# A change to a kernel

A Trainium2 kernel in raw Bass. Each change is traced through the code before it is run; then its result is given, and at the end why.

## The inputs

From the reference program:

~~~python
kernel_name = 'mk_rec_standalone_d1_rec_r8_9dac78'
~~~

The reference program's inputs, by name, type and shape:

~~~text
r_cont_feats: float32 [2048, 13]
r_cat_feats: int32 [2048, 26]
L0_rec_bias: float32 [1]
L0_rec_cat_t1: float32 [26, 12500]
L0_rec_cat_t2: float32 [26, 12500, 64]
L0_rec_cont_t1: float32 [13]
L0_rec_cont_t2: float32 [13, 64]
L0_rec_W1: float32 [2496, 1024]
L0_rec_b1: float32 [1024]
L0_rec_g1: float32 [1024]
L0_rec_be1: float32 [1024]
L0_rec_W2: float32 [1024, 512]
L0_rec_b2: float32 [512]
L0_rec_g2: float32 [512]
L0_rec_be2: float32 [512]
L0_rec_W3: float32 [512, 1]
L0_rec_b3: float32 [1]
~~~

## The kernel

This version passes the check below.

~~~python
from contextlib import ExitStack
import concourse.bass as bass
from concourse import mybir
BATCH, CAT, CONT, VOCAB, DIM = 2048, 26, 13, 12500, 64
H1, H2 = 1024, 512
P = 128
EPS = 1e-5
TILES = BATCH // P
BT = 2
BLOCKS = TILES // BT
BC = BT * P
KT = CAT // 2
ROW = DIM + 1
PAIR = 2 * ROW
C1 = H1 // P
C2 = H2 // P
ACC_BANKS = C1 * BC // 512
TP = 3
CONT_KT = -(-CONT // 2)
NB2 = 512
LEAD = 2
ONE_AHEAD, CAUGHT_UP = 3, 7
AHEAD = 3
AHEAD_FIRST = 5
ADDED_BY_PE = 3
N2 = BATCH // NB2
EMPTY = 1
NORM_PARTS = [(0, 1), (1, 2), (2, 4), (4, 6), (6, 8)]
FM_STEPS = 7
ADDED_EARLY = 8
PAR = 2 * C1 + 4 * C2 + 2
CROWS = CONT + 1
def build(nc, table, cat, cont_t, cont_tab, cont_diag, w1, w2, b1_row, params, out):
    f32, f32r = mybir.dt.float32, mybir.dt.float32r
    i32, bf16 = mybir.dt.int32, mybir.dt.bfloat16
    ACT, ALU, AX = mybir.ActivationFunctionType, mybir.AluOpType, mybir.AxisListType
    ds = bass.ds
    base = -(-nc.sbuf_base // 32) * 32
    cursor = [base]
    def place(name, shape, dtype, size=4):
        n = size
        for d in shape[1:]:
            n *= d
        t = nc.alloc_sbuf_tensor_at(name, shape, dtype, offset=cursor[0])
        cursor[0] += -(-n // 32) * 32
        assert cursor[0] <= nc.sbuf_usable_end, (name, cursor[0])
        return t
    w1_at = cursor[0]
    w1_sb = place("w1_sb", [P, KT, H1], f32)
    h1 = place("h1", [P, C1, BATCH], f32)
    emb = place("emb", [P, BT, KT * PAIR], f32)
    x_sb = place("x_sb", [P, KT, BC], f32)
    w2raw = place("w2raw", [P, C1, H2], f32)
    w2hi = place("w2hi", [P, C1, H2], f32r)
    w2lo = place("w2lo", [P, C1, H2], f32r)
    m_sb = place("m_sb", [CROWS, H1], f32)
    cont_sb = place("cont_sb", [CROWS, BC], f32)
    cont_sq = place("cont_sq", [CONT, BC], f32)
    ctab = place("ctab", [CONT, ROW], f32)
    ctab_sq = place("ctab_sq", [CONT, DIM], f32)
    cnorm = place("cnorm", [CONT, 1], f32)
    diag = place("diag", [P, CONT_KT * CONT], f32)
    idx_all = place("idx_all", [P, (TILES + BT) * CAT], i32)
    idx_off = place("idx_off", [P, CAT], i32)
    idx_now = place("idx_now", [P, BT, CAT], i32)
    ident = place("ident", [P, P], f32)
    par = place("par", [P, PAR], f32)
    junk = place("junk", [P, P], bf16, 2)
    misc_sb = place("misc_sb", [P, BT, ROW + 1], f32)
    last_tot = place("last_tot", [P, BT, PAIR], f32)
    last_add = place("last_add", [P, BT, PAIR], f32)
    ssum = place("ssum", [P, BT, DIM], f32)
    ssum_sq = place("ssum_sq", [P, BT, DIM], f32)
    lin0 = place("lin0", [P, BT], f32)
    lin1 = place("lin1", [P, BT], f32)
    lin = place("lin", [P, TILES], f32)
    ssq = place("ssq", [P, TILES], f32)
    esq = place("esq", [P, TILES, KT], f32)
    eps = place("eps", [P, 1], f32)
    warm = place("warm", [P, 1], f32)
    stats1 = place("stats1", [P, C1, BLOCKS, 6], f32)
    mv1 = place("mv1", [P, C1, 2], f32)
    bn1 = place("bn1", [P, 5, C1], f32)
    kt_bytes = H1 * 4
    hhi = nc.alloc_sbuf_tensor_at("hhi", [P, C1, NB2], f32r, offset=w1_at)
    hlo = nc.alloc_sbuf_tensor_at("hlo", [P, C1, NB2], f32r, offset=w1_at + 4 * kt_bytes)
    hfull = nc.alloc_sbuf_tensor_at("hfull", [P, 2, NB2], f32, offset=w1_at + 8 * kt_bytes)
    cursor[0] = w1_at + 9 * kt_bytes
    esq_sum = place("esq_sum", [P, TILES], f32)
    fm_a = place("fm_a", [P, TILES], f32)
    fm_b = place("fm_b", [P, TILES], f32)
    fm = place("fm", [P, TILES], f32)
    stats2 = place("stats2", [P, C2, N2, 6], f32)
    mv2 = place("mv2", [P, C2, 2], f32)
    bn2 = place("bn2", [P, 6, C2], f32)
    prob = place("prob", [TILES, P, 2], f32)
    ones = place("ones", [P, 2 * TILES], f32)
    w3_last = place("w3_last", [P, 2 * TILES], f32)
    out_shift = place("out_shift", [P, 1], f32)
    raw = h1[:, :, :].rearrange("p c (s n) -> p (c s) n", n=H1)
    STD, RSTD, SCALE, MEAN_SCALE, SHIFT, MEAN = range(6)
    g1, be1 = (par[:, i * C1:(i + 1) * C1] for i in range(2))
    b2, g2, be2, w3 = (par[:, 2 * C1 + i * C2:2 * C1 + (i + 1) * C2] for i in range(4))
    bias_col, b3_col = par[:, PAR - 2:PAR - 1], par[:, PAR - 1:PAR]
    with ExitStack() as ctx:
        bank = [ctx.enter_context(nc.psum_tensor(f"bank{i}", [P, 512], f32)) for i in range(8)]
        acc = [bank[q // 2][:, q % 2 * BC:q % 2 * BC + BC] for q in (0, *range(2, C1), 1)]
        tp = [bank[ACC_BANKS + i][:, 0:BC] for i in range(TP)]
        z = bank[4][0:TILES, 0:P]
        misc = bank[ACC_BANKS][:, BC:BC + BT * 128].rearrange("p (j c) -> p j c", j=BT)
        tot = bank[ACC_BANKS + TP][:, 0:BT * PAIR].rearrange("p (j c) -> p j c", j=BT)
        def sem(name):
            return ctx.enter_context(nc.semaphore(name))
        idx_first, idx_in, par_in, diag_in, ctab_in = sem("idx_first"), sem("idx_in"), sem("par_in"), sem("diag_in"), sem("ctab_in")
        b1_in, cont_ones = sem("b1_in"), sem("cont_ones")
        wc_in = [sem(f"wc_in{j}") for j in range(CONT_KT)]
        w1_in = [sem(f"w1_in{k}") for k in range(KT)]
        cont_in = sem("cont_in")
        off_made, ident_zero, ident_made = sem("off_made"), sem("ident_zero"), sem("ident_made")
        idx_step = sem("idx_step")
        idx_ready = sem("idx_ready")
        gathered = [sem(f"gathered{k}") for k in range(KT)]
        slot_open = sem("slot_open")
        m_done, m_ready = sem("m_done"), sem("m_ready")
        cnorm_ready, cont_sq_ready, cont_used = sem("cnorm_ready"), sem("cont_sq_ready"), sem("cont_used")
        transposed, x_ready = sem("transposed"), sem("x_ready")
        acc_full, last_full = sem("acc_full"), sem("last_full")
        acc_free = [sem(f"acc_free{m}") for m in range(ACC_BANKS)]
        squared, summed = sem("squared"), sem("summed")
        misc_full, misc_read = sem("misc_full"), sem("misc_read")
        fm_step = sem("fm_step")
        stats1_done, mean1_ready = sem("stats1_done"), sem("mean1_ready")
        std1_ready, norm1_ready = sem("std1_ready"), sem("norm1_ready")
        norm_step = sem("norm_step")
        eps_ready = sem("eps_ready")
        w2_in, w2hi_ready, w2_ready = sem("w2_in"), sem("w2hi_ready"), sem("w2_ready")
        h_high, h_full, h_split = sem("h_high"), sem("h_full"), sem("h_split")
        h_used = [sem(f"h_used{k}") for k in range(C1 - 1)]
        acc2_full, acc2_free = sem("acc2_full"), sem("acc2_free")
        stats2_done, mean2_ready = sem("stats2_done"), sem("mean2_ready")
        std2_ready, norm2_ready = sem("std2_ready"), sem("norm2_ready")
        fin_step = sem("fin_step")
        out2_ready, u_ready = sem("out2_ready"), sem("u_ready")
        ones_ready, shift_ready = sem("ones_ready"), sem("shift_ready")
        strip_zero = sem("strip_zero")
        fm_ready, z_done, prob_ready, neg_ready = (
            sem("fm_ready"), sem("z_done"), sem("prob_ready"), sem("neg_ready"))
        out_done = sem("out_done")
        def x_done(b, k):
            return b * KT + (k + 1 + TP)
        def tp_free(b, k):
            if k >= TP:
                return x_done(b, k - TP)
            return b * KT + (k if k else TP)
        def bank2(n, m):
            return bank[(n + 1) % 2 * C2 + m][:, :]
        HELD = [(0, C1 - 1)] + [(2 * m - 1, 2 * m) for m in range(1, ACC_BANKS)]
        LAST_AT = [0, 1, 1, 2, 2, 3, 3, 4]
        W2_AT = {k: k - LEAD for k in range(LEAD, C1 + LEAD)}
        NEXT_AT = {1: 0, 3: 1}
        CLOSE = {1: (1, 2), 2: (2, 2), 3: (1, 2), 4: (1, 2), 5: (1, 2)}
        CLOSE.update({k: (3, 1) for k in (0, *range(6, KT))})
        block = ctx.enter_context(nc.Block())
        @block.sync
        def _(sp):
            first = BT * CAT
            sp.dma_start(idx_all[:, 0:first], cat[:, 0:first]).then_inc(idx_first, 16)
            sp.dma_start(idx_all[:, first:TILES * CAT], cat[:, first:]).then_inc(idx_in, 16)
            rows = w1[CAT * DIM:, :]
            for j in range(CONT_KT):
                held = min(P, CONT * DIM - j * P)
                sp.dma_start(raw[0:held, j, :], rows[j * P:j * P + held, :]).then_inc(wc_in[j], 16)
            sp.wait_ge(cont_ones, 1)
            sp.dma_start(cont_sb[0:CONT, :], cont_t[:, 0:BC]).then_inc(cont_in, 16)
            for k in range(KT):
                sp.dma_start(w1_sb[:, k, :], w1[k * P:(k + 1) * P, :]).then_inc(w1_in[k], 16)
            with sp.Fori(1, BLOCKS) as b:
                sp.wait_ge(cont_used, b + EMPTY)
                sp.dma_start(cont_sb[0:CONT, :], cont_t[:, ds(b * BC, BC)]).then_inc(cont_in, 16)
            for k in range(C1):
                sp.dma_start(w2raw[:, k, :], w2[k * P:(k + 1) * P, :]).then_inc(w2_in, 16)
            sp.wait_ge(neg_ready, 1)
            sp.wait_ge(prob_ready, 1)
            sp.dma_start(out, prob[:, :, :].rearrange("p t c -> p (t c)")).then_inc(out_done, 16)
            sp.wait_ge(out_done, 16)
        @block.gpsimd
        def _(pool):
            nc.gpsimd.iota(idx_off[:, :], pattern=[[VOCAB, CAT]], base=0,
                           channel_multiplier=0).then_inc(off_made, 1)
            nc.gpsimd.memset(ident[:, :], 1.0).then_inc(ident_zero, 1)
            pool.wait_ge(ident_zero, 1)
            nc.gpsimd.affine_select(out=ident[:, :], in_=ident[:, :], compare_op=ALU.is_equal, fill=0.0,
                                    base=0, pattern=[[-1, P]], channel_multiplier=1).then_inc(ident_made, 1)
            def slot_rows(k, g):
                j, half = divmod(g, 2)
                at = k * PAIR + half * ROW
                f = 2 * k + half
                nc.gpsimd.indirect_dma_start(
                    out=emb[:, j, at:at + ROW], out_offset=None, in_=table,
                    in_offset=bass.IndirectOffsetOnAxis(ap=idx_now[:, j, f:f + 1], axis=0),
                ).then_inc(gathered[k], 16)
            def wait_transposed(b, k):
                pool.wait_ge(transposed, b * KT + (KT + k + 1))
            def gather(b, ahead, close):
                for k in range(KT):
                    wait_transposed(b, k - ahead)
                    pool.wait_ge(idx_ready, b * KT + (k + 1))
                    pool.sem_inc(slot_open, 1)
                    for g in range(2 * BT):
                        if k in close and close[k][0] == g:
                            wait_transposed(b, k - close[k][1])
                            pool.sem_inc(slot_open, 1)
                        slot_rows(k, g)
            gather(0, AHEAD_FIRST, {})
            with pool.Fori(1, BLOCKS - 1) as b:
                gather(b, AHEAD, CLOSE)
            gather(BLOCKS - 1, AHEAD, {})
        @block.scalar
        def _(act):
            act.dma_start(diag[:, :], cont_diag).then_inc(diag_in, 16)
            act.dma_start(ctab[:, :], cont_tab).then_inc(ctab_in, 16)
            act.dma_start(par[:, :], params).then_inc(par_in, 16)
            act.dma_start(m_sb[CONT:CROWS, :], b1_row).then_inc(b1_in, 16)
            for free in acc_free:
                act.sem_inc(free, EMPTY)
            act.sem_inc(squared, BT * KT)
            act.sem_inc(x_ready, TP)
            act.wait_ge(ctab_in, 16)
            nc.scalar.activation(ctab_sq[:, :], ctab[:, 0:DIM], ACT.Square,
                                 accum_out=cnorm[:, :]).then_inc(cnorm_ready, 1)
            act.wait_ge(m_done, 1)
            for half in range(2):
                nc.scalar.activation(m_sb[0:CONT, half * 512:(half + 1) * 512], bank[half][0:CONT, :],
                                     ACT.Copy).then_inc(m_ready, 1)
            act.wait_ge(par_in, 16)
            def x_copy(b, k):
                act.wait_ge(transposed, (b + 1) * KT + (k + 1))
                nc.scalar.activation(x_sb[:, k, :], tp[k % TP], ACT.Copy).then_inc(x_ready, 1)
            def square(b, k):
                act.wait_ge(gathered[k], 16 * 2 * BT * (b + 1))
                for j in range(BT):
                    act.wait_ge(squared, (b + 1) * (BT * KT) + (BT * k + j))
                    nc.scalar.activation(junk[:, :], emb[:, j, k * PAIR + 1:k * PAIR + 1 + P], ACT.Square,
                                         accum_out=esq[:, ds(b * BT + j, 1), k]).then_inc(squared, 1)
            def copy_sums(b, m):
                first, second = HELD[m]
                nc.scalar.activation(h1[:, first:second + 1:second - first, ds(b * BC, BC)],
                                     bank[m][:, :].rearrange("p (c n) -> p c n", n=BC),
                                     ACT.Copy).then_inc(acc_free[m], 1)
            def sums_out(b, m):
                act.wait_ge(acc_full, b * ACC_BANKS + (m + 1 + EMPTY))
                copy_sums(b, m)
            def last_sums_out(m):
                act.wait_ge(stats1_done, C1 * (BLOCKS - 1) + HELD[m][1] + 1)
                copy_sums(BLOCKS - 1, m)
            def cont_squares(b):
                act.wait_ge(cont_in, 16 * (b + 1))
                nc.scalar.activation(cont_sq[:, :], cont_sb[0:CONT, :], ACT.Square).then_inc(cont_sq_ready, 1)
            cont_squares(0)
            for k in range(LEAD):
                square(0, k)
                x_copy(0, k)
            with act.Fori(0, BLOCKS - 1) as b:
                for k in range(LEAD, KT):
                    square(b, k)
                    x_copy(b, k)
                    if k == KT // 2:
                        cont_squares(b + 1)
                for m in range(ACC_BANKS):
                    sums_out(b, m)
                    if m in NEXT_AT:
                        square(b + 1, NEXT_AT[m])
                        x_copy(b + 1, NEXT_AT[m])
            b = BLOCKS - 1
            for k in range(LEAD, KT):
                x_copy(b, k)
                if k < ADDED_EARLY:
                    square(b, k)
                if k in W2_AT:
                    i = W2_AT[k]
                    act.wait_ge(w2_in, 16 * C1)
                    nc.scalar.activation(w2hi[:, i, :], w2raw[:, i, :], ACT.Copy).then_inc(w2hi_ready, 1)
            act.wait_ge(eps_ready, 1)
            nc.scalar.activation(warm[:, :], eps[:, :], ACT.Sqrt)
            def std(bn, mv, lo, hi, mean_ready, std_ready):
                act.wait_ge(mean_ready, hi)
                nc.scalar.activation(bn[:, STD, lo:hi], mv[:, lo:hi, 1], ACT.Sqrt,
                                     bias=eps[:, :]).then_inc(std_ready, 1)
            def std1(part_no):
                std(bn1, mv1, *NORM_PARTS[part_no], mean1_ready, std1_ready)
            def hidden_high(n, k):
                src = h1[:, k, n * NB2:(n + 1) * NB2]
                if n >= 1:
                    if k < C1 - 1:
                        act.wait_ge(h_used[k], n)
                    else:
                        act.wait_ge(acc2_full, n * C2)
                nc.scalar.activation(hhi[:, k, :], src, ACT.Relu, bias=bn1[:, SHIFT, k:k + 1],
                                     scale=bn1[:, SCALE, k:k + 1]).then_inc(h_high, 1)
            def hidden_full(n, k):
                i = n * C1 + k
                if i >= 2:
                    act.wait_ge(h_split, i - 1)
                nc.scalar.activation(hfull[:, i % 2, :], h1[:, k, n * NB2:(n + 1) * NB2], ACT.Relu,
                                     bias=bn1[:, SHIFT, k:k + 1],
                                     scale=bn1[:, SCALE, k:k + 1]).then_inc(h_full, 1)
            def sums2_out(n, m):
                act.wait_ge(stats2_done, n * C2 + m + 1)
                nc.scalar.activation(h1[:, m, n * NB2:(n + 1) * NB2], bank2(n, m), ACT.Identity,
                                     bias=b2[:, m:m + 1]).then_inc(acc2_free, 1)
            std1(0)
            act.wait_ge(norm1_ready, 1)
            hidden_high(0, 0)
            std1(1)
            hidden_full(0, 0)
            act.wait_ge(norm1_ready, 2)
            hidden_high(0, 1)
            hidden_full(0, 1)
            std1(2)
            last_sums_out(1)
            act.wait_ge(norm1_ready, 3)
            hidden_high(0, 2)
            hidden_full(0, 2)
            last_sums_out(2)
            std1(3)
            hidden_high(0, 3)
            hidden_full(0, 3)
            act.wait_ge(norm1_ready, 4)
            hidden_high(0, 4)
            hidden_full(0, 4)
            std1(4)
            last_sums_out(3)
            hidden_high(0, 5)
            hidden_full(0, 5)
            last_sums_out(0)
            act.wait_ge(norm1_ready, 5)
            for k in range(6, C1):
                hidden_high(0, k)
                hidden_full(0, k)
            for k in range(ADDED_EARLY, KT):
                square(b, k)
            for n in range(1, N2):
                for k in range(C1):
                    hidden_high(n, k)
                    hidden_full(n, k)
                for m in range(C2):
                    sums2_out(n - 1, m)
            def out2(m, n):
                act.wait_ge(acc2_free, (N2 - 1) * C2 + (m + 1 if n == N2 - 1 else 0))
                x = h1[:, m, n * NB2:(n + 1) * NB2]
                nc.scalar.activation(x, x, ACT.Relu, bias=bn2[:, SHIFT, m:m + 1],
                                     scale=bn2[:, SCALE, m:m + 1]).then_inc(out2_ready, 1)
            for m in range(C2 - 1):
                std(bn2, mv2, m, m + 1, mean2_ready, std2_ready)
                sums2_out(N2 - 1, m)
                act.wait_ge(norm2_ready, m + 1)
                for n in range(N2):
                    out2(m, n)
            m = C2 - 1
            std(bn2, mv2, m, m + 1, mean2_ready, std2_ready)
            act.wait_ge(norm2_ready, m + 1)
            for n in range(N2 - 1):
                out2(m, n)
            act.wait_ge(shift_ready, 1)
            nc.scalar.activation(h1[:, m, (N2 - 1) * NB2:], bank2(N2 - 1, m), ACT.Relu, bias=out_shift[:, :],
                                 scale=bn2[:, SCALE, m:m + 1]).then_inc(out2_ready, 1)
            nc.scalar.activation(warm[:, :], eps[:, :], ACT.Sigmoid)
            act.wait_ge(z_done, 1)
            nc.scalar.activation(prob[:, :, 1], z, ACT.Sigmoid).then_inc(prob_ready, 1)
        @block.vector
        def _(dve):
            for free in (misc_read, fm_step):
                dve.sem_inc(free, EMPTY)
            dve.sem_inc(summed, KT)
            nc.vector.memset(eps[:, :], EPS).then_inc(eps_ready, 1)
            nc.vector.memset(idx_all[:, TILES * CAT:], 0)
            nc.vector.memset(cont_sb[:, :], 1.0).then_inc(cont_ones, 1)
            count = [0]
            def counted(ins):
                count[0] += 1
                ins.then_inc(idx_step, 1)
                dve.wait_ge(idx_step, count[0])
            SCRATCH_KT = 4
            def find_rows(t0, t1, to):
                cols = slice(t0 * CAT, t1 * CAT)
                x = idx_all[:, cols]
                w = emb[:, 1, SCRATCH_KT * PAIR:][:, cols]
                counted(nc.vector.tensor_scalar(w, x, 0, VOCAB, ALU.is_lt, ALU.mult))
                counted(nc.vector.tensor_tensor(w, w, x, ALU.add))
                counted(nc.vector.tensor_scalar(w, w, 0, VOCAB - 1, ALU.max, ALU.min))
                dve.wait_ge(off_made, 1)
                counted(nc.vector.tensor_tensor(to,
                                                w.rearrange("p (t f) -> p t f", f=CAT),
                                                idx_off[:, :].unsqueeze(1).to_broadcast([P, t1 - t0, CAT]),
                                                ALU.add))
            def stage_indices(k, first_tile):
                src = idx_all[:, :].rearrange("p (t f) -> p t f", f=CAT)
                nc.vector.tensor_copy(idx_now[:, :, 2 * k:2 * k + 2],
                                      src[:, ds(first_tile, BT), 2 * k:2 * k + 2]).then_inc(idx_ready, 1)
            dve.wait_ge(idx_first, 16)
            find_rows(0, BT, idx_now[:, :, :])
            dve.sem_inc(idx_ready, SCRATCH_KT)
            dve.wait_ge(idx_in, 16)
            find_rows(BT, TILES, idx_all[:, BT * CAT:TILES * CAT].rearrange("p (t f) -> p t f", f=CAT))
            dve.sem_inc(idx_ready, KT - SCRATCH_KT)
            def add_up(b, k):
                rows = emb[:, :, k * PAIR:(k + 1) * PAIR]
                dve.wait_ge(gathered[k], 16 * 2 * BT * (b + 1))
                if k == 0:
                    nc.vector.tensor_copy(tot, rows).then_inc(summed, 1)
                else:
                    dve.wait_ge(summed, (b + 1) * KT + k)
                    nc.vector.tensor_tensor(tot, rows, tot, ALU.add).then_inc(summed, 1)
            def keep_misc(b):
                dve.wait_ge(misc_full, b + 1)
                dve.wait_ge(x_ready, x_done(b, 0))
                nc.vector.tensor_copy(misc_sb[:, :, :], misc[:, :, 0:ROW + 1]).then_inc(misc_read, 1)
            def fm_terms(b, tot):
                def done_steps(n):
                    dve.wait_ge(fm_step, FM_STEPS * b + (n + EMPTY))
                dve.wait_ge(misc_read, b + (1 + EMPTY))
                nc.vector.tensor_tensor(ssum[:, :, :], tot[:, :, 1:1 + DIM], misc_sb[:, :, 0:DIM],
                                        ALU.add).then_inc(fm_step, 1)
                nc.vector.tensor_tensor(lin0[:, :], tot[:, :, 0], misc_sb[:, :, DIM],
                                        ALU.add).then_inc(fm_step, 1)
                done_steps(2)
                nc.vector.tensor_tensor(ssum[:, :, :], tot[:, :, 1 + DIM:1 + P], ssum[:, :, :],
                                        ALU.add).then_inc(fm_step, 1)
                nc.vector.tensor_tensor(lin1[:, :], tot[:, :, PAIR - 1], lin0[:, :], ALU.add).then_inc(fm_step, 1)
                done_steps(4)
                nc.vector.tensor_tensor(ssum_sq[:, :, :], ssum[:, :, :], ssum[:, :, :],
                                        ALU.mult).then_inc(fm_step, 1)
                nc.vector.scalar_tensor_tensor(out=lin[:, ds(b * BT, BT)], in0=misc_sb[:, :, DIM + 1],
                                               scalar=-0.5, in1=lin1[:, :], op0=ALU.mult,
                                               op1=ALU.add).then_inc(fm_step, 1)
                done_steps(6)
                nc.vector.tensor_reduce(ssq[:, ds(b * BT, BT)], ssum_sq[:, :, :], AX.X,
                                        ALU.add).then_inc(fm_step, 1)
            def stats(b, m):
                dve.wait_ge(acc_free[m], b + (1 + EMPTY))
                for c in HELD[m]:
                    nc.vector.bn_stats(stats1[:, c, ds(b, 1), :].rearrange("p b s -> p (b s)"),
                                       h1[:, c, ds(b * BC, BC)]).then_inc(stats1_done, 1)
            def start_block(b, k):
                add_up(b, k)
                stage_indices(k, (b + 1) * BT)
                if k == 0:
                    keep_misc(b)
            for k in range(LEAD):
                start_block(0, k)
            with dve.Fori(0, BLOCKS - 1) as b:
                for k in range(LEAD, KT):
                    add_up(b, k)
                    stage_indices(k, (b + 1) * BT)
                dve.wait_ge(summed, (b + 2) * KT)
                fm_terms(b, tot)
                for m in range(ACC_BANKS):
                    stats(b, m)
                    if m in NEXT_AT:
                        start_block(b + 1, NEXT_AT[m])
            b = BLOCKS - 1
            for k in range(LEAD, KT):
                if k < ADDED_EARLY:
                    add_up(b, k)
                if k == ADDED_EARLY - 1:
                    dve.wait_ge(summed, (b + 1) * KT + ADDED_EARLY)
                    nc.vector.tensor_copy(last_tot[:, :, :], tot).then_inc(summed, 1)
                if k in W2_AT:
                    i = W2_AT[k]
                    dve.wait_ge(w2hi_ready, i + 1)
                    nc.vector.tensor_tensor(w2lo[:, i, :], w2raw[:, i, :], w2hi[:, i, :].bitcast(f32),
                                            ALU.subtract).then_inc(w2_ready, 1)
            steps = [0]
            def chained(ins):
                steps[0] += 1
                ins.then_inc(norm_step, 1)
                dve.wait_ge(norm_step, steps[0])
            def norm(bn, mv, bias, g, be, lo, hi, std_ready, part_no, norm_ready):
                mean, one = mv[:, lo:hi, 0], hi - lo == 1
                if bias is not None:
                    chained(nc.vector.tensor_tensor(bn[:, MEAN, lo:hi], mean, bias[:, lo:hi], ALU.add))
                    mean = bn[:, MEAN, lo:hi]
                dve.wait_ge(std_ready, part_no + 1)
                chained(nc.vector.reciprocal(bn[:, RSTD, lo:hi], bn[:, STD, lo:hi]))
                scaled = nc.vector.tensor_tensor(bn[:, SCALE, lo:hi], g[:, lo:hi], bn[:, RSTD, lo:hi], ALU.mult)
                if one:
                    steps[0] += 1
                    scaled.then_inc(norm_step, 1)
                    chained(nc.vector.scalar_tensor_tensor(
                        out=bn[:, MEAN_SCALE, lo:hi], in0=bn[:, RSTD, lo:hi], scalar=g[:, lo:hi],
                        in1=mean, op0=ALU.mult, op1=ALU.mult))
                else:
                    chained(scaled)
                    chained(nc.vector.tensor_tensor(bn[:, MEAN_SCALE, lo:hi], mean,
                                                    bn[:, SCALE, lo:hi], ALU.mult))
                nc.vector.tensor_tensor(bn[:, SHIFT, lo:hi], be[:, lo:hi], bn[:, MEAN_SCALE, lo:hi],
                                        ALU.subtract).then_inc(norm_ready, 1)
            def last_stats(c):
                dve.wait_ge(last_full, LAST_AT[c] + 1)
                nc.vector.bn_stats(stats1[:, c, b, :], acc[c]).then_inc(stats1_done, 1)
            def mean1(c):
                dve.wait_ge(stats1_done, C1 * b + c + 1)
                nc.vector.bn_aggr(mv1[:, c, :],
                                  stats1[:, c, :, :].rearrange("p b s -> p (b s)")).then_inc(mean1_ready, 1)
            def norm1(part_no):
                lo, hi = NORM_PARTS[part_no]
                dve.wait_ge(mean1_ready, hi)
                norm(bn1, mv1, None, g1, be1, lo, hi, std1_ready, part_no, norm1_ready)
            def h_low(n, k):
                i = n * C1 + k
                dve.wait_ge(h_full, i + 1)
                nc.vector.tensor_tensor(hlo[:, k, :], hfull[:, i % 2, :], hhi[:, k, :].bitcast(f32),
                                        ALU.subtract).then_inc(h_split, 1)
            def statistics2(n, m):
                dve.wait_ge(acc2_full, n * C2 + m + 1)
                nc.vector.bn_stats(stats2[:, m, n, :], bank2(n, m)).then_inc(stats2_done, 1)
            last_stats(0)
            mean1(0)
            norm1(0)
            last_stats(1)
            mean1(1)
            last_stats(2)
            norm1(1)
            last_stats(3)
            mean1(2)
            mean1(3)
            h_low(0, 0)
            h_low(0, 1)
            norm1(2)
            last_stats(4)
            last_stats(5)
            mean1(4)
            mean1(5)
            h_low(0, 2)
            last_stats(6)
            last_stats(7)
            mean1(6)
            mean1(7)
            norm1(3)
            h_low(0, 3)
            norm1(4)
            for k in range(4, C1):
                h_low(0, k)
            for i, strip in enumerate((ones, w3_last)):
                nc.vector.memset(strip[:, :], 0.0).then_inc(strip_zero, 1)
                dve.wait_ge(strip_zero, i + 1)
            nc.vector.memset(ones[:, TILES:TILES + 1], 1.0).then_inc(ones_ready, 1)
            nc.vector.tensor_copy(w3_last[:, TILES:TILES + 1], w3[:, C2 - 1:]).then_inc(ones_ready, 1)
            rows = emb[:, :, :].rearrange("p j (k c) -> p j c k", c=PAIR)[:, :, :, ADDED_EARLY:KT]
            chained(nc.vector.tensor_reduce(last_add[:, :, :], rows, AX.X, ALU.add))
            chained(nc.vector.tensor_tensor(last_tot[:, :, :], last_tot[:, :, :], last_add[:, :, :], ALU.add))
            fm_terms(b, last_tot)
            dve.wait_ge(fm_step, FM_STEPS * BLOCKS + EMPTY)
            dve.wait_ge(squared, (BLOCKS + 1) * BT * KT)
            chained(nc.vector.tensor_reduce(esq_sum[:, :], esq[:, :, :], AX.X, ALU.add))
            chained(nc.vector.tensor_tensor(fm_a[:, :], ssq[:, :], esq_sum[:, :], ALU.subtract))
            chained(nc.vector.scalar_tensor_tensor(out=fm_b[:, :], in0=fm_a[:, :], scalar=0.5, in1=lin[:, :],
                                                   op0=ALU.mult, op1=ALU.add))
            nc.vector.tensor_scalar(fm[:, :], fm_b[:, :], bias_col, b3_col, ALU.add, ALU.add).then_inc(fm_ready, 1)
            for n in range(1, N2):
                for k in range(C1):
                    h_low(n, k)
                for m in range(C2):
                    statistics2(n - 1, m)
            def weighted(m, n):
                dve.wait_ge(out2_ready, m * N2 + n + 1)
                cols = slice(n * NB2, (n + 1) * NB2)
                u, x, w = h1[:, 0, cols], h1[:, m, cols], w3[:, m:m + 1]
                if m == 0:
                    nc.vector.tensor_scalar(u, x, w, None, ALU.mult).then_inc(u_ready, 1)
                else:
                    dve.wait_ge(u_ready, (m - 1) * N2 + n + 1)
                    nc.vector.scalar_tensor_tensor(out=u, in0=x, scalar=w, in1=u, op0=ALU.mult,
                                                   op1=ALU.add).then_inc(u_ready, 1)
            def mean2(m):
                dve.wait_ge(stats2_done, (N2 - 1) * C2 + m + 1)
                nc.vector.bn_aggr(mv2[:, m, :],
                                  stats2[:, m, :, :].rearrange("p n s -> p (n s)")).then_inc(mean2_ready, 1)
                dve.wait_ge(mean2_ready, m + 1)
            for m in range(C2):
                statistics2(N2 - 1, m)
                mean2(m)
                norm(bn2, mv2, b2, g2, be2, m, m + 1, std2_ready, m, norm2_ready)
                if m < C2 - 1:
                    for n in range(N2 - (m == C2 - 2)):
                        weighted(m, n)
            dve.wait_ge(norm2_ready, C2)
            scale, shift = bn2[:, SCALE, m:m + 1], bn2[:, SHIFT, m:m + 1]
            nc.vector.scalar_tensor_tensor(out=out_shift[:, :], in0=scale, scalar=b2[:, m:m + 1], in1=shift,
                                           op0=ALU.mult, op1=ALU.add).then_inc(shift_ready, 1)
            weighted(m - 1, N2 - 1)
            for n in range(ADDED_BY_PE, N2):
                weighted(m, n)
            dve.wait_ge(prob_ready, 1)
            nc.vector.tensor_scalar(prob[:, :, 0], prob[:, :, 1], -1.0, 1.0, ALU.mult, ALU.add).then_inc(neg_ready, 1)
        @block.tensor
        def _(pe):
            for free in (cont_used, acc_full):
                pe.sem_inc(free, EMPTY)
            pe.sem_inc(transposed, KT)
            pe.wait_ge(diag_in, 16)
            for j in range(CONT_KT):
                pe.wait_ge(wc_in[j], 16)
                rows = P if 2 * j + 1 < CONT else DIM
                for half in range(2):
                    done = nc.tensor.matmul(bank[half][0:CONT, :], diag[0:rows, j * CONT:(j + 1) * CONT],
                                            raw[0:rows, j, half * 512:(half + 1) * 512],
                                            start=(j == 0), stop=(j == CONT_KT - 1))
            done.then_inc(m_done, 1)
            pe.wait_ge(ident_made, 1)
            pe.wait_ge(ctab_in, 16)
            pe.wait_ge(cnorm_ready, 1)
            pe.wait_ge(m_ready, 2)
            pe.wait_ge(b1_in, 16)
            def transpose(b, k):
                s = k % TP
                if k == TP:
                    pe.wait_ge(misc_read, b + (1 + EMPTY))
                pe.wait_ge(gathered[k], 16 * 2 * BT * (b + 1))
                pe.wait_ge(x_ready, tp_free(b, k))
                for j in range(BT):
                    done = nc.tensor.transpose(tp[s][:, j * P:(j + 1) * P],
                                               emb[:, j, k * PAIR + 1:k * PAIR + 1 + P], ident[:, :])
                done.then_inc(transposed, 1)
            def x_wait(b, k):
                pe.wait_ge(x_ready, x_done(b, k))
                pe.wait_ge(w1_in[k], 16)
            def product(k, c, stop=False):
                return nc.tensor.matmul(acc[c], w1_sb[:, k, c * P:(c + 1) * P], x_sb[:, k, :], start=False,
                                        stop=stop, skip_group_check=True)
            def multiply(b, k):
                x_wait(b, k)
                for c in range(C1):
                    if k == KT - 1 and c == C1 - 1:
                        pe.wait_ge(stats1_done, C1 * (BLOCKS - 1) + 1)
                    done = product(k, c, k == KT - 1)
                    if k == KT - 1 and c in (0, 2, 4, 6, 7):
                        done.then_inc(last_full, 1)
            def finish(b):
                for k in range(KT - LEAD, KT):
                    x_wait(b, k)
                for m in range(ACC_BANKS):
                    for k in range(KT - LEAD, KT):
                        for c in HELD[m]:
                            done = product(k, c, k == KT - 1)
                    done.then_inc(acc_full, 1)
                    if m in NEXT_AT:
                        if NEXT_AT[m] == 0:
                            misc_products(b + 1)
                        transpose(b + 1, NEXT_AT[m])
            def misc_products(b):
                pe.wait_ge(cont_in, 16 * (b + 1))
                pe.wait_ge(x_ready, tp_free(b, 0))
                pe.wait_ge(cont_sq_ready, b + 1)
                for j in range(BT):
                    cols = slice(j * P, (j + 1) * P)
                    nc.tensor.matmul(misc[:, j, 0:ROW], cont_sb[0:CONT, cols], ctab[:, :], start=True, stop=True)
                    done = nc.tensor.matmul(misc[:, j, ROW:ROW + 1], cont_sq[:, cols], cnorm[:, :],
                                            start=True, stop=True)
                done.then_inc(misc_full, 1)
            def continuous(b):
                for m in range(ACC_BANKS):
                    pe.wait_ge(acc_free[m], b + EMPTY)
                    for c in HELD[m]:
                        done = nc.tensor.matmul(acc[c], m_sb[:, c * P:(c + 1) * P], cont_sb[:, :],
                                                start=(c == HELD[m][0]), stop=False, skip_group_check=True)
                done.then_inc(cont_used, 1)
            misc_products(0)
            for k in range(LEAD):
                transpose(0, k)
            with pe.Fori(0, BLOCKS - 1) as b:
                continuous(b)
                for k in range(LEAD, KT):
                    transpose(b, k)
                    multiply(b, k - LEAD)
                finish(b)
            b = BLOCKS - 1
            continuous(b)
            done = 0
            for k in range(LEAD, KT):
                transpose(b, k)
                behind = LEAD if k < ONE_AHEAD else 1 if k < CAUGHT_UP else 0
                for i in range(done, k + 1 - behind):
                    multiply(b, i)
                done = k + 1 - behind
            terms = ((w2hi, hhi), (w2lo, hhi), (w2hi, hlo))
            def products(n, k, m, which):
                cols = slice(m * P, (m + 1) * P)
                for i in which:
                    w, x = terms[i]
                    done = nc.tensor.matmul(bank2(n, m), w[:, k, cols], x[:, k, :],
                                            start=(k == 0 and i == 0), stop=(k == C1 - 1 and i == 2))
                if k == C1 - 1 and i == 2:
                    done.then_inc(acc2_full, 1)
                return done
            pe.wait_ge(summed, BLOCKS * KT + ADDED_EARLY + 1)
            for n in range(N2 - 1):
                if n == 1:
                    for m in range(ACC_BANKS):
                        pe.wait_ge(acc_free[m], BLOCKS + EMPTY)
                if n >= 2:
                    pe.wait_ge(acc2_free, (n - 1) * C2)
                for k in range(C1):
                    pe.wait_ge(h_high, n * C1 + k + 1)
                    pe.wait_ge(w2_ready, k + 1)
                    for m in range(C2):
                        products(n, k, m, (0, 1))
                    pe.wait_ge(h_split, n * C1 + k + 1)
                    for m in range(C2):
                        done = products(n, k, m, (2,))
                    if k < C1 - 1:
                        done.then_inc(h_used[k], 1)
            n = N2 - 1
            pe.wait_ge(acc2_free, (n - 1) * C2)
            for m in range(C2):
                for k in range(C1):
                    if m == 0:
                        pe.wait_ge(h_split, n * C1 + k + 1)
                    products(n, k, m, (0, 1, 2))
            def z_parts(m, n, strip, stop=False):
                for t in range(n * NB2 // P, (n + 1) * NB2 // P):
                    done = nc.tensor.matmul(z, strip[:, TILES - t:2 * TILES - t], h1[:, m, t * P:(t + 1) * P],
                                            start=False, stop=stop, skip_group_check=True)
                return done
            pe.wait_ge(acc2_free, (N2 - 1) * C2)
            pe.wait_ge(ones_ready, 2)
            pe.wait_ge(fm_ready, 1)
            nc.tensor.matmul(z, fm[:, :], ident[:, :], start=True, stop=False, skip_group_check=True)
            for n in range(ADDED_BY_PE):
                pe.wait_ge(u_ready, (C2 - 2) * N2 + n + 1)
                z_parts(0, n, ones)
            m = C2 - 1
            for n in range(ADDED_BY_PE):
                pe.wait_ge(out2_ready, m * N2 + n + 1)
                z_parts(m, n, w3_last, True)
            for n in range(ADDED_BY_PE, N2):
                pe.wait_ge(u_ready, m * N2 + n + 1 - ADDED_BY_PE)
                done = z_parts(0, n, ones, True)
            done.then_inc(z_done, 1)
def kernel(**inputs):
    import numpy as np
    import concourse.bacc as bacc
    from concourse.bass_utils import run_bass_kernel_spmd
    x = {k.replace("L0_rec_", ""): np.asarray(v) for k, v in inputs.items()}
    table = np.empty((CAT, VOCAB, ROW), np.float32)
    table[0::2, :, 0], table[0::2, :, 1:] = x["cat_t1"][0::2], x["cat_t2"][0::2]
    table[1::2, :, DIM], table[1::2, :, :DIM] = x["cat_t1"][1::2], x["cat_t2"][1::2]
    cat = np.ascontiguousarray(x["r_cat_feats"].reshape(TILES, P, CAT).transpose(1, 0, 2).reshape(P, TILES * CAT))
    cont_t = np.ascontiguousarray(x["r_cont_feats"].T)
    cont_tab = np.concatenate([x["cont_t2"], x["cont_t1"][:, None]], axis=1)
    cont_diag = np.zeros((P, CONT_KT, CONT), np.float32)
    for f in range(CONT):
        cont_diag[(f % 2) * DIM:(f % 2 + 1) * DIM, f // 2, f] = x["cont_t2"][f]
    cols = [x[n].reshape(-1, P).T for n in ("g1", "be1", "b2", "g2", "be2", "W3")]
    cols += [np.broadcast_to(x[n].reshape(1, 1), (P, 1)) for n in ("bias", "b3")]
    arrays = {
        "table": table.reshape(CAT * VOCAB, ROW), "cat": cat, "cont_t": cont_t, "cont_tab": cont_tab,
        "cont_diag": cont_diag.reshape(P, CONT_KT * CONT), "w1": x["W1"], "w2": x["W2"],
        "b1_row": x["b1"].reshape(1, H1),
        "params": np.concatenate(cols, axis=1),
    }
    arrays = {f"in_{k}": np.ascontiguousarray(v) for k, v in arrays.items()}
    nc = bacc.Bacc("TRN2", target_bir_lowering=False, num_devices=1)
    args = [nc.dram_tensor(k, v.shape, mybir.dt.from_np(v.dtype), kind="ExternalInput").ap()
            for k, v in arrays.items()]
    out = nc.dram_tensor("out", (BATCH, 2), mybir.dt.float32, kind="ExternalOutput").ap()
    build(nc, *args, out.rearrange("(t p) c -> t (p c)", p=P))
    r = run_bass_kernel_spmd(nc, [arrays], core_ids=[0])
    return r.results[0]["out"]
~~~

## The check

Each version is built for the chip and then run in the instruction-level simulator with its race detector on. The run must end, and the outputs must be finite and agree with the reference within bounds. A version can fail by a data race, a semaphore race, a deadlock, NaN or inf, wrong values, a read of memory that it has not written, or a refusal by the build. The simulator fills memory that was never written with NaN and refuses most reads of bytes that still belong to an earlier tile.

## Change 1, to the kernel above

~~~diff
--- before.py
+++ after.py
@@ -120,6 +120,7 @@
         idx_step = sem("idx_step")
         idx_ready = sem("idx_ready")
         gathered = [sem(f"gathered{k}") for k in range(KT)]
+        last_rows = sem("last_rows")
         slot_open = sem("slot_open")
         m_done, m_ready = sem("m_done"), sem("m_ready")
         cnorm_ready, cont_sq_ready, cont_used = sem("cnorm_ready"), sem("cont_sq_ready"), sem("cont_used")
@@ -155,7 +156,7 @@
         def bank2(n, m):
             return bank[(n + 1) % 2 * C2 + m][:, :]
         HELD = [(0, C1 - 1)] + [(2 * m - 1, 2 * m) for m in range(1, ACC_BANKS)]
-        LAST_AT = [0, 1, 1, 2, 2, 3, 3, 4]
+        LAST_AT = [0, 1, 2, 3, 3, 4, 4, 5]
         W2_AT = {k: k - LEAD for k in range(LEAD, C1 + LEAD)}
         NEXT_AT = {1: 0, 3: 1}
         CLOSE = {1: (1, 2), 2: (2, 2), 3: (1, 2), 4: (1, 2), 5: (1, 2)}
@@ -191,17 +192,17 @@
             pool.wait_ge(ident_zero, 1)
             nc.gpsimd.affine_select(out=ident[:, :], in_=ident[:, :], compare_op=ALU.is_equal, fill=0.0,
                                     base=0, pattern=[[-1, P]], channel_multiplier=1).then_inc(ident_made, 1)
-            def slot_rows(k, g):
+            def slot_rows(k, g, landed):
                 j, half = divmod(g, 2)
                 at = k * PAIR + half * ROW
                 f = 2 * k + half
                 nc.gpsimd.indirect_dma_start(
                     out=emb[:, j, at:at + ROW], out_offset=None, in_=table,
                     in_offset=bass.IndirectOffsetOnAxis(ap=idx_now[:, j, f:f + 1], axis=0),
-                ).then_inc(gathered[k], 16)
+                ).then_inc(landed, 16)
             def wait_transposed(b, k):
                 pool.wait_ge(transposed, b * KT + (KT + k + 1))
-            def gather(b, ahead, close):
+            def gather(b, ahead, close, last=False):
                 for k in range(KT):
                     wait_transposed(b, k - ahead)
                     pool.wait_ge(idx_ready, b * KT + (k + 1))
@@ -210,11 +211,11 @@
                         if k in close and close[k][0] == g:
                             wait_transposed(b, k - close[k][1])
                             pool.sem_inc(slot_open, 1)
-                        slot_rows(k, g)
+                        slot_rows(k, g, last_rows if last and k == KT - 1 and g >= BT else gathered[k])
             gather(0, AHEAD_FIRST, {})
             with pool.Fori(1, BLOCKS - 1) as b:
                 gather(b, AHEAD, CLOSE)
-            gather(BLOCKS - 1, AHEAD, {})
+            gather(BLOCKS - 1, AHEAD, {}, True)
         @block.scalar
         def _(act):
             act.dma_start(diag[:, :], cont_diag).then_inc(diag_in, 16)
@@ -236,8 +237,14 @@
             def x_copy(b, k):
                 act.wait_ge(transposed, (b + 1) * KT + (k + 1))
                 nc.scalar.activation(x_sb[:, k, :], tp[k % TP], ACT.Copy).then_inc(x_ready, 1)
-            def square(b, k):
-                act.wait_ge(gathered[k], 16 * 2 * BT * (b + 1))
+            def last_x_copy(j):
+                act.wait_ge(transposed, (BLOCKS + 1) * KT + j)
+                cols = slice(j * P, (j + 1) * P)
+                nc.scalar.activation(x_sb[:, KT - 1, cols], tp[(KT - 1) % TP][:, cols], ACT.Copy).then_inc(x_ready, 1)
+            def square(b, k, last=False):
+                if last:
+                    act.wait_ge(last_rows, 16 * BT)
+                act.wait_ge(gathered[k], 16 * (2 * BT * (b + 1) - (BT if last else 0)))
                 for j in range(BT):
                     act.wait_ge(squared, (b + 1) * (BT * KT) + (BT * k + j))
                     nc.scalar.activation(junk[:, :], emb[:, j, k * PAIR + 1:k * PAIR + 1 + P], ACT.Square,
@@ -272,7 +279,7 @@
                         square(b + 1, NEXT_AT[m])
                         x_copy(b + 1, NEXT_AT[m])
             b = BLOCKS - 1
-            for k in range(LEAD, KT):
+            for k in range(LEAD, KT - 1):
                 x_copy(b, k)
                 if k < ADDED_EARLY:
                     square(b, k)
@@ -280,8 +287,10 @@
                     i = W2_AT[k]
                     act.wait_ge(w2_in, 16 * C1)
                     nc.scalar.activation(w2hi[:, i, :], w2raw[:, i, :], ACT.Copy).then_inc(w2hi_ready, 1)
+            last_x_copy(0)
             act.wait_ge(eps_ready, 1)
             nc.scalar.activation(warm[:, :], eps[:, :], ACT.Sqrt)
+            last_x_copy(1)
             def std(bn, mv, lo, hi, mean_ready, std_ready):
                 act.wait_ge(mean_ready, hi)
                 nc.scalar.activation(bn[:, STD, lo:hi], mv[:, lo:hi, 1], ACT.Sqrt,
@@ -338,7 +347,7 @@
                 hidden_high(0, k)
                 hidden_full(0, k)
             for k in range(ADDED_EARLY, KT):
-                square(b, k)
+                square(b, k, k == KT - 1)
             for n in range(1, N2):
                 for k in range(C1):
                     hidden_high(n, k)
@@ -516,8 +525,8 @@
                 nc.vector.bn_stats(stats2[:, m, n, :], bank2(n, m)).then_inc(stats2_done, 1)
             last_stats(0)
             mean1(0)
+            last_stats(1)
             norm1(0)
-            last_stats(1)
             mean1(1)
             last_stats(2)
             norm1(1)
@@ -625,16 +634,44 @@
             def x_wait(b, k):
                 pe.wait_ge(x_ready, x_done(b, k))
                 pe.wait_ge(w1_in[k], 16)
-            def product(k, c, stop=False):
-                return nc.tensor.matmul(acc[c], w1_sb[:, k, c * P:(c + 1) * P], x_sb[:, k, :], start=False,
+            def product(k, c, stop=False, cols=slice(0, BC)):
+                return nc.tensor.matmul(acc[c][:, cols], w1_sb[:, k, c * P:(c + 1) * P], x_sb[:, k, cols], start=False,
                                         stop=stop, skip_group_check=True)
             def multiply(b, k):
                 x_wait(b, k)
                 for c in range(C1):
-                    if k == KT - 1 and c == C1 - 1:
+                    product(k, c)
+            def last_transpose(j):
+                b, k = BLOCKS - 1, KT - 1
+                if j == 0:
+                    pe.wait_ge(gathered[k], 16 * (2 * BT * (b + 1) - BT))
+                else:
+                    pe.wait_ge(last_rows, 16 * BT)
+                pe.wait_ge(x_ready, tp_free(b, k) if j == 0 else x_done(b, k))
+                nc.tensor.transpose(tp[k % TP][:, j * P:(j + 1) * P], emb[:, j, k * PAIR + 1:k * PAIR + 1 + P],
+                                    ident[:, :]).then_inc(transposed, 1)
+            def last_products():
+                b, k = BLOCKS - 1, KT - 1
+                tile = [slice(j * P, (j + 1) * P) for j in range(BT)]
+                x_wait(b, k - 1)
+                for c in range(C1):
+                    if c == C1 // 2:
+                        last_transpose(0)
+                    product(k - 1, c)
+                x_wait(b, k)
+                for c in (0, C1 - 1):
+                    product(k, c, False, tile[0])
+                last_transpose(1)
+                for c in (1, 2):
+                    product(k, c, False, tile[0])
+                pe.wait_ge(x_ready, x_done(b, k) + 1)
+                for c in range(C1):
+                    if 3 <= c < C1 - 1:
+                        product(k, c, False, tile[0])
+                    if c == C1 - 1:
                         pe.wait_ge(stats1_done, C1 * (BLOCKS - 1) + 1)
-                    done = product(k, c, k == KT - 1)
-                    if k == KT - 1 and c in (0, 2, 4, 6, 7):
+                    done = product(k, c, True, tile[1])
+                    if c in (0, 1, 2, 4, 6, 7):
                         done.then_inc(last_full, 1)
             def finish(b):
                 for k in range(KT - LEAD, KT):
@@ -677,12 +714,13 @@
             b = BLOCKS - 1
             continuous(b)
             done = 0
-            for k in range(LEAD, KT):
+            for k in range(LEAD, KT - 1):
                 transpose(b, k)
                 behind = LEAD if k < ONE_AHEAD else 1 if k < CAUGHT_UP else 0
-                for i in range(done, k + 1 - behind):
+                for i in range(done, min(k + 1 - behind, KT - 2)):
                     multiply(b, i)
                 done = k + 1 - behind
+            last_products()
             terms = ((w2hi, hhi), (w2lo, hhi), (w2hi, hlo))
             def products(n, k, m, which):
                 cols = slice(m * P, (m + 1) * P)
@@ -700,16 +738,22 @@
                         pe.wait_ge(acc_free[m], BLOCKS + EMPTY)
                 if n >= 2:
                     pe.wait_ge(acc2_free, (n - 1) * C2)
-                for k in range(C1):
+                def high_products(k):
                     pe.wait_ge(h_high, n * C1 + k + 1)
                     pe.wait_ge(w2_ready, k + 1)
                     for m in range(C2):
                         products(n, k, m, (0, 1))
+                def low_products(k):
                     pe.wait_ge(h_split, n * C1 + k + 1)
                     for m in range(C2):
                         done = products(n, k, m, (2,))
                     if k < C1 - 1:
                         done.then_inc(h_used[k], 1)
+                high_products(0)
+                for k in range(1, C1):
+                    high_products(k)
+                    low_products(k - 1)
+                low_products(C1 - 1)
             n = N2 - 1
             pe.wait_ge(acc2_free, (n - 1) * C2)
             for m in range(C2):
~~~

### Trace

1. Hunks in order.
- New semaphore `last_rows`.
- `LAST_AT` becomes `[0, 1, 2, 3, 3, 4, 4, 5]`.
- Pool: `slot_rows` takes its semaphore. In the last block, k=12 with g>=2 goes to `last_rows`.
- ACT: `last_x_copy(j)` copies halves of tp[0] (bank 4) into `x_sb[:, 12]`, `square` gets a `last` form, and the x_copy loop stops at k=11.
- DVE: `last_stats(1)` moves ahead of `norm1(0)`.
- PE: `product` gets `cols`, and `multiply` loses its k=12 code. `last_transpose` and `last_products` are new, with `last_full` incremented at c in (0,1,2,4,6,7).
- PE loop of the last block is shortened.
- Layer 2: high products of k run before low products of k-1.

2. Gathers. `gathered[12]` receives 7*4 increments of 16 in blocks 0..6 and 2 in block 7, so 480. `16 * (2 * BT * (b + 1) - BT)` = 16*30 = 480. g=0,1 have j=0 and g=2,3 have j=1, so `last_rows` reaches 32 = 16*BT for tile 1 only. Both waits need the whole total, so a partial DMA count cannot satisfy them. `square(7,12,True)` waits for both totals. The DVE reduction over emb k=8..12 has no direct wait, but it follows `last_full`, which PE raises after waiting on `last_rows`; that closes it.

3. Transpose counts. Before the new code `transposed` is 13+91+12 = 116. The first `last_transpose` gives 117 and the second 118; `last_x_copy(j)` waits for 9*13+j+... Taken exactly, `(BLOCKS + 1) * KT + j` = 117 and 118. Both match. `x_ready` is 3+91+12 = 106 before, then 107 and 108; `x_done(7,12)` = 91+16 = 107, and the later wait is 108. These match too.

4. Bank 4. Could the second transpose write columns 128:256 while ACT reads 0:128 of the same bank? For j=1 PE waits `x_ready >= 107`, which is the first half copy finished. For j=0, `tp_free(7,12)` = `x_done(7,9)`, the previous user of slot 0. Closed.

5. Coverage of products. k=10 runs `range(done, min(11, 11))`, so multiply(10) runs; k=11 gives range(11, 11), empty. `last_products` then does k=11 for all c, with the transpose at c=4. For k=12, tile 0: c=0,7, then 1,2, then 3..6 inside the loop; tile 1: all eight. Every accumulator gets each half once. Values are sound.

6. Deadlock around the tail. ACT's first half copy needs only transpose 0; PE's transpose 1 needs that copy; ACT's Sqrt warm-up needs `eps_ready`, set at the start. No cycle.

7. `last_full` counts: c=0→1, c=1→2, c=2→3, c=4→4, c=6→5, c=7→6. `last_stats(c)` waits for `LAST_AT[c] + 1`: 1, 2, 3, 4, 4, 5, 5, 6. All are reachable.

8. Which banks hold these? `acc` walks q in (0,2,3,4,5,6,7,1): acc[0] and acc[7] in bank 0, acc[1] and acc[2] in bank 1, acc[3], acc[4] in bank 2, acc[5], acc[6] in bank 3. Question: does DVE ever read a bank that PE may still write?
- Bank 0: acc[0] is read after count 1, and PE's remaining write, acc[7] tile 1, stands behind `pe.wait_ge(stats1_done, C1 * (BLOCKS - 1) + 1)` = 57, the finish of last_stats(0). Closed.
- Bank 2: both chunks wait for 4, raised by c=4. Closed.
- Bank 3: both wait for 5, raised by c=6. Closed.
- Bank 1: last_stats(1) waits for 2, raised by c=1's tile 1 product. PE's next instruction is `product(k, 2, True, tile[1])`, writing acc[2], also bank 1. Nothing between makes PE wait for stats1_done 58, and DVE waits for 3 only before last_stats(2).
In the earlier text acc[1] waited for 2, raised then at c=2, so both chunks were finished.

9. Could something else order that pair? PE's only stop afterwards is the wait for 57 at c=7, which comes after c=2's product and concerns acc[0]. DVE's path to last_stats(1) is last_stats(0), mean1(0), then `last_full >= 2`; none depends on c=2's matmul. Timing may let the matmul end while last_stats(0) runs, but that is no ordering. The columns are disjoint, yet the Trainium skill's PSUM page says a TensorE write and a VectorE read of one bank and quadrant collide even at different addresses, and that guarding goes by bank. All 128 partitions are used by both. The surrounding code guards bank 0 and bank 4 on exactly this ground.

10. ACT's `last_sums_out(1)` waits for 56+2+1 = 59, both statistics of bank 1, so ACT adds no conflict. Moving `norm1(0)` later only delays norm1_ready; last_stats(1) needs nothing from ACT's `std1` or what ACT does after it.

11. Layer 2. `high_products(k)` then `low_products(k-1)`: start stays at k=0, i=0; stop and `acc2_full` at k=7, i=2, in the final low call. `hidden_high(1,k)` waits for `h_used[k] >= 1`, raised after low of k, which follows both readers of hhi[k]. high(0,k+1) needs h_high produced in ACT's n=0 sequence, which awaits only DVE and last_full, so no cycle. hlo rewrites follow h_full, which follows the same h_used wait.

12. Weighing: counts, values and the other banks hold. The one defect is bank 1, DVE's read of acc[1] against PE's write of acc[2], unordered by any semaphore. Whether the simulated timing overlaps is uncertain, but the detector looks for missing order. The forecast is a PSUM bank conflict reported as a data race.

Verdict before the run: it fails with a data race (chance of passing: 17 in 100).

### Result

The version failed with a data race.

~~~text
PsumBankConflict: PSUM bank conflict (core 0): DVE READ(bank1) and the earlier PE WRITE(bank1) both use PSUM bank 1, partitions 0-31, and nothing orders them: the earlier instruction is PE instruction #1149 and engine DVE is only synchronized with PE instructions through #1148.
Prior Instruction I-2757 :  PE Matmult out=[dt.float32@bank1_set+384:[[512, 128], [1, 128]]] in=[dt.float32@x_sb_52_set+3200:[[3328, 128], [1, 128]], dt.float32@w1_sb_49_set+12544:[[13312, 128], [1, 128]]] start_tensor_calc=False stop_tensor_calc=True tile_size=(128, 128) tile_position=(0, 0)  update:S[last_full]++1
Current Instruction I-1984 : DVE BNStats wait:S[last_full]>=2 out=[dt.float32@stats1_81_set+90:[[384, 128], [1, 6]]] in=[dt.float32@bank1_set:[[512, 128], [1, 256]]]  update:S[stats1_done]++1
~~~

## Trying a fix

Step 8 found this fault. DVE I-1984 is `last_stats(1)` at `last_full` >= 2; PE I-2757 (#1149), writing bank 1 from column 384, is the c=2, `tile[1]` product, while #1148 is c=1's. A repair must make acc[1] wait for c=2's count, 3; the other banks already wait.

~~~diff
--- before.py
+++ after.py
@@ -157,5 +157,5 @@
             return bank[(n + 1) % 2 * C2 + m][:, :]
         HELD = [(0, C1 - 1)] + [(2 * m - 1, 2 * m) for m in range(1, ACC_BANKS)]
-        LAST_AT = [0, 1, 2, 3, 3, 4, 4, 5]
+        LAST_AT = [0, 2, 2, 3, 3, 4, 4, 5]
         W2_AT = {k: k - LEAD for k in range(LEAD, C1 + LEAD)}
         NEXT_AT = {1: 0, 3: 1}
~~~

`last_stats(1)` now waits for 3, which c=2 raises with the last write into bank 1, so both reads of that bank follow it. PE reaches c=2 without needing anything that `norm1(0)` or later DVE work makes, and its wait for 57 at c=7 is met by `last_stats(0)`, so no cycle arises. The increment at c=1 only keeps the later counts in place. A fault in the split copies or layer 2's new order could still be hidden, but their counts and banks check out. Chance of passing: 92 in 100.

The patched version passed the check.

The pass confirms that the wait for 3 closes the bank 1 race, and no second fault showed; the patched version was not run on a chip. The patch cures the fault and adds no more order than bank 1 needs. The wait for 3 is not the only possible repair, as the "must" in the try says: a PE wait for `stats1_done` 58 before c=2's `tile[1]` product would also order the pair. The patch gives up the start of `last_stats(1)` at c=1, and leaves that increment as a place-holder that nothing waits for by itself. No other bank needs mending. No run tested the split copies or layer 2's new order alone.

## Why change 1 failed

The rule is that two engines may not use one PSUM bank and quadrant unless a semaphore orders their accesses. The check enforces it, and the Trainium skill's PSUM page gives it for disjoint columns as well. Before the change, the second count of `last_full` was raised at c=2, after both halves of bank 1 had been written, so the wait for 2 protected that bank. Change 1 raises the second count at c=1, before the last write to acc[2], and `last_stats(1)` still waits for 2.

On a chip the skill page gives `PSUM_COLLISION` and wrong read data if the accesses overlap. Whether they overlap here is a matter of timing and was not run. `last_stats(0)` and `mean1(0)` run first on DVE and may hide it.

The trace in hindsight. The forecast was right, by the right cause. Steps 8 and 9 decided it: one found the unordered pair, the other closed the escape through the wait for 57.

Step 11 has one false generality: "`hidden_high(1,k)` waits for `h_used[k] >= 1`". This holds for k=0 to 6; k=7 waits for `acc2_full` >= 1*4 = 4. The step's sentence on `hlo` rewrites, which names the same `h_used` wait, needs the same exception for k=7. The finding does not change.

The patched version keeps the split last gather, the half copies and the reordered layer 2 products, and it passed, so the pass agrees with the findings of steps 2 to 6 and of step 11, apart from its k=7 statements, for the simulator only. Step 9's timing doubt about the failing version stays open for a chip.

To carry over. When a change moves a completion count earlier so that a reader starts sooner, list every accumulator that shares a PSUM bank and quadrant with the reader, and check that every write to each of them comes before the new count or behind a wait for the reader to finish.
